# A change to a kernel

A Trainium2 kernel in raw Bass. Each change is traced through the code before it is run; then its result is given, and at the end why.

## The inputs

From the reference program:

~~~python
kernel_name = 'mk_seq_preln_d1_jaxref_r8_bb5e73'
~~~

The reference program's inputs, by name, type and shape:

~~~text
L0_attn_x: float32 [4, 1024, 128]
L0_attn_Wp: float32 [128, 128]
L0_attn_bp: float32 [128]
L0_attn_Wq: float32 [128, 128]
L0_attn_bq: float32 [128]
L0_attn_Wk: float32 [128, 128]
L0_attn_bk: float32 [128]
L0_attn_Wv: float32 [128, 128]
L0_attn_bv: float32 [128]
L0_attn_Wo: float32 [128, 128]
L0_attn_bo: float32 [128]
L0_ffn_shared_w1: float32 [512, 128]
L0_ffn_shared_b1: float32 [512]
L0_ffn_shared_w2: float32 [128, 512]
L0_ffn_shared_b2: float32 [128]
L0_ffn_router_w: float32 [8, 128]
L0_ffn_router_b: float32 [8]
L0_ffn_spec_w1: float32 [8, 512, 128]
L0_ffn_spec_b1: float32 [8, 512]
L0_ffn_spec_w2: float32 [8, 128, 512]
L0_ffn_spec_b2: float32 [8, 128]
~~~

## The kernel

This version passes the check below. Parts that the changes do not touch are left out, as marked.

~~~python
import concourse.bass as bass
from concourse import mybir
from contextlib import ExitStack
P = 128
BATCHES, SEQ, D = 4, 1024, 128
TOKENS = BATCHES * SEQ
HEADS = 16
HEAD_DIM = D // HEADS
NEIGH = 3
FF = 512
FC = FF // P
EXPERTS = 8
EPS = 1e-5
TB = SEQ // P
TILES = TOKENS // P
GROUPS = P // HEADS
GT = SEQ // GROUPS
SLOT = 512
SJ = SLOT // P
# ... lines 20 to 23 left out
SLOT_TILES = 2 * TOKENS // SLOT + EXPERTS - 1
PAD_TOKEN = 4 * TOKENS
SH_TILES = TOKENS // SLOT
def preln_local_attention_moe(nc, x, attn_w, bo, sw1_t, sb1, sw2_t, sb2, rb,
                              ew1_t, ew2_t, eb, out):
    fp32, fp32r = mybir.dt.float32, mybir.dt.float32r
    bf16, int32 = mybir.dt.bfloat16, mybir.dt.int32
    ALU = mybir.AluOpType
    ACT = mybir.ActivationFunctionType
    X = mybir.AxisListType.X
# ... lines 34 to 36 left out
    with ExitStack() as ctx:
        def sb(name, shape, dt=fp32):
            return ctx.enter_context(nc.sbuf_tensor(name, shape, dt))
        def sem(name):
            return ctx.enter_context(nc.semaphore(name))
        bank = [ctx.enter_context(nc.psum_tensor(f"bank{i}", [P, 512], fp32)) for i in range(8)]
        ident = sb("ident", [P, P])
        score_mask = sb("score_mask", [P, 2 * P - HEADS])
        expand = sb("expand", [P, GROUPS, P], fp32r)
        before = sb("before", [P, P], bf16)
# ... lines 47 to 54 left out
        at = [0]
# ... lines 56 to 65 left out
        x_all = sb("x_all", [P, TILES, D])
# ... lines 67 to 75 left out
        b_tile = sb("b_tile", [P, SLOT_TILES, FC + 1])
        sb1_sb = sb("sb1_sb", [P, FC])
        sb2_sb = sb("sb2_sb", [P, 1])
        raw = [sb(f"raw{i}", [P, FF]) for i in range(2)]
# ... lines 80 to 87 left out
        at = [0]
# ... lines 89 to 96 left out
        q_sb = piece(SEQ)
        k_sb = piece(SEQ + 2)
        v_sb = [piece(SEQ + 2) for _ in range(2)]
        prod = piece(NEIGH * SEQ).rearrange("p (n t) -> p n t", n=NEIGH)
# ... lines 101 to 103 left out
        at[0] = 0
# ... lines 105 to 110 left out
        passed_n = piece(SLOT_TILES * EXPERTS).rearrange("p (s e) -> p s e", e=EXPERTS)
        at[0] = 0
        y_back = [piece(2 * 4 * D).rearrange("p (t kd) -> p t kd", t=4) for _ in range(TILES // 4)]
        warm = sb("warm", [P, 8])
        st = sb("st", [P, TB, 6])
        mv = sb("mv", [P, TILES, 2])
        rstd = sb("rstd", [P, TILES])
        shift = sb("shift", [P, TILES])
        st2 = sb("st2", [P, TB, 6])
        mv2 = sb("mv2", [P, TB, 2])
# ... lines 121 to 127 left out
        p_hi = sb("p_hi", [P, NEIGH, GT], fp32r)
        p_lo = sb("p_lo", [P, NEIGH, GT], fp32r)
# ... lines 130 to 144 left out
        slot_expert = sb("slot_expert", [P, SLOT_TILES])
# ... lines 146 to 153 left out
        SH_OUT = 7
        scores_at = bank[2][:, 0:NEIGH * GT]
# ... lines 156 to 161 left out
        x_in = [sem(f"x_in{b}") for b in range(BATCHES)]
        w_in = sem("w_in")
        bias_in = sem("bias_in")
        raw_in = [sem(f"raw_in{i}") for i in range(2)]
        raw_hi = sem("raw_hi")
        raw_lo = sem("raw_lo")
        const_ready = sem("const_ready")
        pool_step, dve_step = sem("pool_step"), sem("dve_step")
# ... lines 170 to 172 left out
        stat1, norm1 = sem("stat1"), sem("norm1")
# ... lines 174 to 177 left out
        prod_done = sem("prod_done")
# ... lines 179 to 182 left out
        spread = sem("spread")
        weighted_v = sem("weighted_v")
        pow1, shift1_done = sem("pow1"), sem("shift1_done")
        pad_ready = sem("pad_ready")
        y_ready = sem("y_ready")
        resid = sem("resid")
# ... lines 189 to 197 left out
        scattered = [sem(f"scattered{c}") for c in range(BATCHES)]
        ends_known = sem("ends_known")
        tables = sem("tables")
        biases = sem("biases")
# ... lines 202 to 229 left out
            def link(ins):
                n[0] += 1
                ins.then_inc(signal, 1)
                eng.wait_ge(signal, n[0])
            return link
        def wait(eng, signal, value):
            if not isinstance(value, int) or value > 0:
                eng.wait_ge(signal, value)
        def steady(eng, first, last, step):
            assert first % 2 == 0 and (last - first) % 2 == 1
            with eng.Fori(0, (last - first + 1) // 2) as pair:
                for par in range(2):
                    step(eng, pair * 2 + (first + par), par, pair + first // 2)
        def pipeline(eng, tiles, ahead, behind, step, done=0):
            first, last = behind + behind % 2, tiles - 1 - ahead
            if (last - first) % 2 == 0:
                last -= 1
            for i in range(done - ahead, first):
                step(eng, i, i % 2, i // 2)
            steady(eng, first, last, step)
            for i in range(last + 1, tiles + behind):
                step(eng, i, i % 2, i // 2)
        def runs(i, back, tiles):
            return not isinstance(i, int) or 0 <= i - back < tiles
# ... lines 254 to 261 stand in the diff
            return weighted if c < BATCHES - 1 or half == 0 else prod_as_weighted
        def shared_tiles(b):
            return range((b - 2) * SEQ // SLOT, (b - 1) * SEQ // SLOT) if b >= 2 else ()
        SH_FIRST_LEFT = (BATCHES - 2) * SEQ // SLOT
        SH_ROOMY = SH_FIRST_LEFT + 1
        def sh_bank(i, c):
            return bank[c % 2] if i < SH_ROOMY else bank[(0, 1, 3, 4)[c]]
        def sh_hidden(i, c):
            return raw[c % 2][:, :] if i < SH_ROOMY else h_sb[:, c, :]
        def sh_yt(i):
            return raw[0][:, :] if i < SH_ROOMY else yt[i % 2]
        def sh_chunk_before(i, c):
            return FC * i + c - (1 if i < SH_ROOMY else c if i == SH_ROOMY else 3)
        def raw_piece(n):
            if n < 2:
                src, dst = (sw1_t, sw2_t)[n], sw
                e = None
            else:
                e = (n - 2) // 2
                src, dst = (ew1_t, ew2_t)[n % 2][e], w_all[:, e]
            dst = sw[:, :, :] if e is None else w_all[:, e, :, :]
            return src, dst[:, 2 * (n % 2), :], dst[:, 2 * (n % 2) + 1, :]
        @block.sync
        def _(sp):
            for b in range(BATCHES):
                sp.dma_start(x_all[:, b * TB:(b + 1) * TB, :],
                             x[b].rearrange("(t p) d -> p t d", p=P)).then_inc(x_in[b], 16)
                if b == 0:
                    sp.wait_ge(x_in[0], 16)
            for n in range(WEIGHT_PIECES):
                wait(sp, raw_lo, n - 1)
                src = raw_piece(n)[0]
                if n % 2:
                    sp.dma_start(raw[n % 2][:, :].rearrange("p (c d) -> p c d", c=FC),
                                 src.rearrange("(c p) d -> p c d", p=P)).then_inc(raw_in[n % 2], 16)
                else:
                    sp.dma_start(raw[n % 2][:, :], src).then_inc(raw_in[n % 2], 16)
# ... lines 299 to 307 left out
            sp.wait_ge(raw_lo, WEIGHT_PIECES)
            sp.wait_ge(sh.up, FC * SH_TILES)
            def load_weights(sp, i, par, half, layer):
                k = i + 1
                if runs(i, -1, SLOT_TILES):
                    e = sp.value_load(slot_w[0:1, bass.ds(k, 1)], min_val=0, max_val=EXPERTS - 1)
                    wait(sp, (ex.up, ex.down)[layer], FC * (k - 1))
# ... lines 315 to 318 left out
            def load_rows(sp, i, par, half):
                k = i + 2
                if runs(i, -2, SLOT_TILES):
                    wait(sp, ex.tin, k - 1)
                    wait(sp, ex.idx, k - 1)
# ... lines 324 to 343 left out
            for g in range(TILES // 4):
                sp.wait_ge(summed, g + 1)
                sp.dma_start(out_view(g), x_all[:, g * 4:(g + 1) * 4, :]).then_inc(out_done, 16)
            sp.wait_ge(out_done, 16 * (TILES // 4))
        @block.gpsimd
        def _(pool):
# ... lines 350 to 356 left out
            def add_bo(b):
                pool.wait_ge(norm1, b + 1)
                pool.wait_ge(w_in, W_LOADS)
                xb = x_all[:, b * TB:(b + 1) * TB, :]
                g.tensor_tensor(xb, xb, bo_bc[:, :].unsqueeze(1).to_broadcast([P, TB, D]), ALU.add)\
                    .then_inc(bo_added, 1)
# ... lines 363 to 368 stand in the diff
            def scale1(b):
                cols = slice(b * TB, (b + 1) * TB)
                pool.wait_ge(stat1, b + 1)
                link(g.tensor_scalar_add(rstd[:, cols], mv[:, cols, 1], EPS))
                g.tensor_tensor(rstd[:, cols], rstd[:, cols], half_neg[:, cols], ALU.pow).then_inc(pow1, 1)
            def products(b):
# ... lines 375 to 382 stand in the diff
                                 base=HEAD_DIM * (P - HEADS), pattern=[[-HEAD_DIM, 2 * P - HEADS]],
                                 channel_multiplier=1))
            link(g.affine_select(out=score_mask[:, :], in_=score_mask[:, :], compare_op=ALU.is_ge, fill=0.0,
                                 base=HEAD_DIM - 1 - HEAD_DIM * (P - HEADS),
                                 pattern=[[HEAD_DIM, 2 * P - HEADS]], channel_multiplier=-1))
            link(g.memset(expand_raw[:, :], 0.0))
            link(g.affine_select(out=expand_raw[:, :], in_=expand_raw[:, :], compare_op=ALU.not_equal,
                                 fill=1.0, base=0, pattern=[[-HEADS, GROUPS], [-1, HEADS], [0, HEAD_DIM]],
                                 channel_multiplier=1))
            link(g.tensor_copy(expand[:, :, :].rearrange("p g d -> p (g d)"), expand_raw[:, :]))
# ... lines 393 to 399 left out
            link(g.tensor_copy(base[:, :], region_start[:, :]))
            link(g.iota(slot_no[:, :], pattern=[[1, SLOT_TILES]], base=0, channel_multiplier=0,
                        allow_small_or_imprecise_dtypes=True))
# ... lines 403 to 409 stand in the diff
                if POOL_PRODUCTS <= b < BATCHES:
                    products(b)
                for _ in range(PIECES_AT[b]):
                    split_weights(next(pieces))
                if b >= 2:
# ... lines 415 to 417 left out
                    link(g.iota(rows[c % 2][:, :, D:D + 1], pattern=[[2 * P, TB], [0, 1]], base=2 * c * SEQ,
# ... lines 419 to 421 left out
                    if c == BATCHES - 1:
                        link(g.memset(pad_rows, 0.0))
                        link(g.memset(pad_rows[:, :, D:D + 1], float(PAD_TOKEN)))
                        g.memset(pad_rows[:, :, D + 1:D + 2], -1.0).then_inc(pad_ready, 1)
# ... lines 426 to 432 left out
            def put_tile(pool, i, par, half):
                k = i - 2
                if runs(i, 2, SLOT_TILES):
                    wait(pool, ex.y_out[par], (half - 1) * 16 * SJ)
                    pool.wait_ge(ex.idx, k + 1)
                    g.tensor_copy(y_row[par][:, :], y_rows[:, bass.ds(k * SJ, SJ)]).then_inc(ex.row, 1)
# ... lines 439 to 447 left out
            for g4 in range(TILES // 4):
                pool.wait_ge(scaled, g4 + 1)
                pool.wait_ge(second_in, g4 + 1)
                part = x_all[:, g4 * 4:(g4 + 1) * 4, :]
                g.tensor_tensor(part, y_back[g4][:, :, D:2 * D], part, ALU.add).then_inc(summed, 1)
        @block.scalar
        def _(act):
            a = nc.scalar
            act.dma_start(attn_sb[:, :], attn_w).then_inc(w_in, 16)
            act.dma_start(bo_bc[:, :], bo.rearrange("(a n) -> a n", a=1).to_broadcast([P, D])).then_inc(w_in, 16)
            act.dma_start(rb_bc[:, :], rb.rearrange("(a n) -> a n", a=1).to_broadcast([P, EXPERTS])).then_inc(w_in, 16)
# ... lines 459 to 461 left out
            def transposed2(act, a, c):
                if 0 <= c < BATCHES:
                    for j in range(2):
                        act.wait_ge(t2_ready, 2 * c + j + 1)
                        a.activation(xt_hi[:, c * SEQ + j * 512:c * SEQ + (j + 1) * 512], bank[5 + j][:, :],
                                     ACT.Copy).then_inc(xt_hi_done, 1)
# ... lines 468 to 474 stand in the diff
                    last = a.activation(dst[:, t, 0:D], x_all[:, b * TB + t, :], ACT.Identity,
                                        bias=sh[:, src_tile + t:src_tile + t + 1],
                                        scale=r[:, src_tile + t:src_tile + t + 1])
                last.then_inc(done, 1)
            def norm1_batch(b):
                wait(act, proj_ready, 8 * (b - 1) + 2 if b else 0)
                act.wait_ge(shift1_done, b + 1)
                norm(b, b * TB, rstd, shift, xn, norm1)
            def load_function(function):
                col = warm_uses[0]
                warm_uses[0] += 1
                a.activation(warm[:, col:col + 1], mv[:, 0, 0:1], function)
            warm_uses = [0]
            def shared_gelu(i):
                for c in range(FC):
                    n = FC * i + c
                    act.wait_ge(sh.up, n + 1)
                    if i != SH_ROOMY:
                        wait(act, sh.h_lo, sh_chunk_before(i, c))
                    if c == 0 and i < SH_ROOMY:
                        act.wait_ge(raw_lo, WEIGHT_PIECES)
                        wait(act, sh.tout, i)
                    bias = sb1_sb[:, c:c + 1]
                    a.activation(sh_hidden(i, c), sh_bank(i, c)[:, :], ACT.Gelu_apprx_tanh, bias=bias)
                    wait(act, sh.down, n - FC + 1)
                    a.activation(h_hi[:, c, :], sh_bank(i, c)[:, :], ACT.Gelu_apprx_tanh, bias=bias)\
                        .then_inc(sh.gelu, 1)
            def shared_out(i):
                act.wait_ge(sh.down, FC * (i + 1))
                wait(act, sh.tout, i - 1)
                a.activation(sh_yt(i), bank[SH_OUT][:, :], ACT.Identity, bias=sb2_sb[:, 0:1]).then_inc(sh.yt, 1)
            norm1_batch(0)
            act.wait_ge(comb_ready, 1)
            a.activation(wcomb[:, :], bank[0][:, 0:3 * D], ACT.Copy).then_inc(comb_w, 1)
            def evacuate(b, j):
# ... lines 510 to 512 left out
                if which == 0:
                    a.activation(dst, bank[j % 2][:, :], ACT.Copy).then_inc(proj_out, 1)
                else:
                    a.activation(dst, bank[j % 2][:, :], ACT.Identity, bias=bcomb[:, which - 1:which],
                                 scale=SCALE if which == 1 else 1.0).then_inc(proj_out, 1)
            def halo(b, buf, uses, done):
                act.wait_ge(proj_out, 8 * b + uses)
                a.activation(buf[:, 0:1], buf[:, SEQ:SEQ + 1], ACT.Copy)
                a.activation(buf[:, SEQ + 1:SEQ + 2], buf[:, 1:2], ACT.Copy).then_inc(done, 1)
            def exp_scores(c):
                act.wait_ge(shifted, c + 1)
                a.activation(soft[:, :, :], soft[:, :, :], ACT.Exp).then_inc(exps, 1)
            for b in range(BATCHES):
# ... lines 526 to 532 stand in the diff
                evacuate(b, 3)
                if b >= 1:
                    exp_scores(b - 1)
                evacuate(b, 4)
# ... lines 537 to 543 stand in the diff
                transposed2(act, a, b - 2)
                if b == 2:
                    act.wait_ge(bias_in, 16 * 3)
                for i in shared_tiles(b - 1)[1:]:
# ... lines 548 to 552 left out
                if b + 1 < BATCHES:
                    norm1_batch(b + 1)
                for i in shared_tiles(b)[:1]:
                    shared_out(i)
                for i in shared_tiles(b)[1:]:
# ... lines 558 to 565 stand in the diff
                shared_out(i - 1)
                shared_gelu(i)
                if i == SH_FIRST_LEFT:
                    transposed2(act, a, BATCHES - 1)
            shared_out(SH_TILES - 1)
            def slot_act(act, i, par, half):
                ph, tiles = ex, SLOT_TILES
                if runs(i, -1, tiles):
                    k = i + 1
                    act.wait_ge(ph.tin, k + 1)
                    wait(act, ph.up, FC * (k - 1))
                    a.activation(xs_hi[1 - par], bank[TIN][:, :], ACT.Copy).then_inc(ph.xs_hi, 1)
                if runs(i, 0, tiles):
                    for c in range(FC):
                        act.wait_ge(ph.up, FC * i + c + 1)
                        wait(act, ph.h_lo, FC * (i - 1) + c + 1)
                        if c in ACT_HIGH:
                            wait(act, ph.down, FC * (i - 1) + c + 1)
                        bias = b_tile[:, bass.ds(i, 1), c:c + 1].rearrange("p a b -> p (a b)")
                        last = a.activation(h_sb[:, c, :], bank[c][:, :], ACT.Gelu_apprx_tanh, bias=bias)
                        if c in ACT_HIGH:
                            last = a.activation(h_hi[:, c, :], bank[c][:, :], ACT.Gelu_apprx_tanh, bias=bias)
                        last.then_inc(ph.gelu, 1)
                if runs(i, 2, tiles):
                    k = i - 2
                    act.wait_ge(ph.tout, k + 1)
                    wait(act, ph.y_out[par], (half - 1) * 16 * SJ)
                    a.activation(y_sb[par], bank[TOUT][:, :].rearrange("p (j d) -> p j d", j=SJ), ACT.Copy)\
                        .then_inc(ph.y, 1)
                if runs(i, 1, tiles):
                    k = i - 1
                    act.wait_ge(ph.down, FC * i)
                    wait(act, ph.tout, k - 1)
# ... lines 599 to 605 stand in the diff
            for g in range(TILES // 4):
                act.wait_ge(y_in[g], 16)
                for t in range(4):
                    first = y_back[g][:, t, D:2 * D]
                    last = a.activation(first, first, ACT.Copy, scale=gate1[:, g * 4 + t:g * 4 + t + 1])
                last.then_inc(scaled, 1)
        @block.vector
# ... lines 613 to 632 stand in the diff
                v.scalar_tensor_tensor(shift[:, cols], mv[:, cols, 0], -1.0, rstd[:, cols], ALU.mult, ALU.mult)\
                    .then_inc(shift1_done, 1)
            stats1_batch(0)
            shift1(0)
            dve.wait_ge(comb_ready, 1)
            link(v.tensor_tensor(bcomb[:, :], bank[1][:, 0:3], bqkv_sb, ALU.add))
            v.tensor_scalar(bcomb[:, 0:1], bcomb[:, 0:1], SCALE, None, ALU.mult).then_inc(comb_b, 1)
            link(v.tensor_copy(rw_parts[:, 0, :], rw_sb))
            v.tensor_tensor(rw_parts[:, 1, :], rw_sb, rw_parts[:, 0, :].bitcast(fp32), ALU.subtract)\
                .then_inc(rw_split, 1)
# ... lines 643 to 650 stand in the diff
                s = scores_at.rearrange("p (n t) -> p n t", n=NEIGH)
                link(v.tensor_reduce(top[:, :], s.rearrange("p n t -> p t n"), X, ALU.max))
                v.tensor_tensor(soft[:, :, :], s, top[:, :].unsqueeze(1).to_broadcast([P, NEIGH, GT]),
                                ALU.subtract).then_inc(shifted, 1)
            def softmax(c):
                dve.wait_ge(exps, c + 1)
                link(v.tensor_reduce(inv[:, :], soft[:, :, :].rearrange("p n t -> p t n"), X, ALU.add))
                link(v.reciprocal(inv[:, :], inv[:, :]))
                v.tensor_tensor(soft[:, :, :], soft[:, :, :], inv[:, :].unsqueeze(1).to_broadcast([P, NEIGH, GT]),
                                ALU.mult).then_inc(probs, 1)
                dve.wait_ge(probs_hi, c + 1)
                v.tensor_tensor(p_lo[:, :, :], soft[:, :, :], p_hi[:, :, :].bitcast(fp32), ALU.subtract)\
                    .then_inc(probs_lo, 1)
            def products(b):
# ... lines 665 to 692 stand in the diff
                link(v.tensor_single_scalar(guess[:, :], rstd2[:, :].bitcast(int32), 1, ALU.arith_shift_right))
                link(v.tensor_scalar(rstd2[:, :].bitcast(int32), guess[:, :], -1.0, float(0x5f3759df),
                                     ALU.mult, ALU.add))
                for _ in range(3):
                    link(v.tensor_tensor(square[:, :], rstd2[:, :], rstd2[:, :], ALU.mult))
                    link(v.tensor_tensor(square[:, :], square[:, :], neg_half[:, :], ALU.mult))
                    link(v.scalar_tensor_tensor(rstd2[:, :], square[:, :], 1.5, rstd2[:, :], ALU.add, ALU.mult))
                link(v.scalar_tensor_tensor(shift2[:, :], mv2[:, :, 0], -1.0, rstd2[:, :], ALU.mult, ALU.mult))
                if c >= 2:
                    dve.wait_ge(scattered[c - 2], 16 * 2 * TB)
                    dve.wait_ge(t2_ready, 2 * (c - 1))
                for t in range(TB):
                    last = v.tensor_scalar(rows[c % 2][:, t, 0:D], x_all[:, c * TB + t, :], rstd2[:, t:t + 1],
                                           shift2[:, t:t + 1], ALU.mult, ALU.add)
                last.then_inc(norm2, 1)
                dve.wait_ge(norm2, c + 1)
# ... lines 709 to 716 left out
            def choose(c):
# ... lines 718 to 731 left out
                v.tensor_tensor(either[:, :, :], sel1[:, :, :], sel2[:, :, :], ALU.add).then_inc(chosen, 1)
                v.tensor_tensor(gap[:, c * TB:(c + 1) * TB], m2[:, :], m1[:, :], ALU.subtract).then_inc(gap_ready, 1)
            def place(c):
# ... lines 735 to 740 left out
                with nc.allow_low_precision(reason="row numbers are small integers"):
                    link(v.tensor_reduce(pos1[:, tiles], sel1[:, :, :], X, ALU.add))
                    v.tensor_reduce(pos2[:, tiles], sel2[:, :, :], X, ALU.add).then_inc(routed, 1)
                dve.wait_ge(routed, c + 1)
            def shared_split(i, chunks=range(FC)):
                for c in chunks:
                    n = FC * i + c
                    dve.wait_ge(sh.gelu, n + 1)
                    wait(dve, sh.down, n - FC + 1)
                    v.tensor_tensor(h_lo[:, c, :], sh_hidden(i, c), h_hi[:, c, :].bitcast(fp32),
                                    ALU.subtract).then_inc(sh.h_lo, 1)
            def shared_add(i):
                dve.wait_ge(sh.tout, i + 1)
                part = x_all[:, i * SJ:(i + 1) * SJ, :]
                v.tensor_tensor(part, bank[SH_OUT][:, :].rearrange("p (j d) -> p j d", j=SJ), part,
                                ALU.add).then_inc(sh.y, 1)
# ... lines 757 to 759 left out
            def slot_tables():
# ... lines 761 to 772 left out
                link(v.tensor_reduce(n_passed[:, :], passed_n, X, ALU.add))
                link(v.tensor_tensor(n_passed[:, :], slot_no[:, :], n_passed[:, :], ALU.subtract))
                link(v.tensor_scalar(row_of[:, :], slot_expert[:, :], float(REGION), None, ALU.mult))
                link(v.scalar_tensor_tensor(row_f[:, :], n_passed[:, :], float(SLOT), row_of[:, :],
                                            ALU.mult, ALU.add))
                link(v.tensor_scalar(slot_row[:, :], row_f[:, :], float(PAD_ROW), None, ALU.min))
                v.tensor_scalar(slot_w[:, :], slot_expert[:, :], float(EXPERTS - 1), None, ALU.min)\
                    .then_inc(tables, 1)
            def slot_biases():
                dve.wait_ge(bias_in, 16 * 3)
                link(v.tensor_tensor(passed, region_start[:, :].unsqueeze(1).to_broadcast(full),
                                     row_of[:, :].unsqueeze(2).to_broadcast(full), ALU.is_equal))
# ... lines 785 to 793 stand in the diff
                    shared_split(i, (2, 3))
                if b >= 1:
# ... lines 796 to 801 stand in the diff
                    weigh(b - 1, 0)
                if b >= 2:
                    choose(b - 2)
                for i in shared_tiles(b - 1)[1:]:
                    shared_add(i)
                for i in shared_tiles(b)[:1]:
                    shared_split(i)
                if b >= 2:
# ... lines 810 to 838 stand in the diff
            shared_add(SH_FIRST_LEFT)
            place(b)
            expert_ends()
            for i in range(SH_FIRST_LEFT + 1, SH_TILES):
# ... lines 843 to 851 stand in the diff
                    k, kpar = i + 1, 1 - par
                    dve.wait_ge(ph.rows_in[kpar], (half + par + 1) * 16)
                    v.scalar_tensor_tensor(y_rows[:, bass.ds(k * SJ, SJ)], xs[kpar][:, :, D + 1],
                                           slot_expert[:, bass.ds(k, 1)], xs[kpar][:, :, D],
                                           ALU.is_equal, ALU.add).then_inc(ph.idx, 1)
                    dve.wait_ge(ph.xs_hi, k + 1)
                    v.tensor_tensor(xs_lo[kpar], bank[TIN][:, :], xs_hi[kpar].bitcast(fp32),
                                    ALU.subtract).then_inc(ph.xs_lo, 1)
                if runs(i, 0, tiles):
                    for c in range(FC):
                        dve.wait_ge(ph.gelu, FC * i + c + 1)
                        wait(dve, ph.down, FC * (i - 1) + c + 1)
                        if c not in ACT_HIGH:
                            v.tensor_copy(h_hi[:, c, :], h_sb[:, c, :]).then_inc(ph.h_hi, 1)
                            dve.wait_ge(ph.h_hi, (FC - len(ACT_HIGH)) * i + c // 2 + 1)
                        v.tensor_tensor(h_lo[:, c, :], h_sb[:, c, :], h_hi[:, c, :].bitcast(fp32),
                                        ALU.subtract).then_inc(ph.h_lo, 1)
# ... lines 869 to 872 left out
            v.tensor_tensor(gate2[:, :], gate1[:, :], gap[:, :], ALU.mult).then_inc(gates, 1)
# ... lines 874 to 882 left out
        def _(pe):
# ... lines 884 to 889 left out
            def project(b, uses):
                for j in uses:
                    use = 8 * b + j
                    wait(pe, proj_out, use - 1)
                    wait(pe, sh.gelu, FC * sum(len(shared_tiles(o)) for o in range(b)) if j < 2 else 0)
                    to = bank[use % 2]
                    if j < 2:
# ... lines 897 to 899 left out
                        for t in range(4):
                            last = m.transpose(to[:, t * D:(t + 1) * D], xn[:, 4 * j + t, :], ident[:, :])
                    else:
                        if j == 2:
                            pe.wait_ge(comb_w, 1)
                            pe.wait_ge(proj_out, 8 * b + 2)
                        w = (j - 2) // 2
                        last = m.matmul(to[:, :], wcomb[:, w * D:(w + 1) * D], xnt[:, (j % 2) * 512:(j % 2 + 1) * 512],
# ... lines 908 to 934 stand in the diff
                        last = m.matmul(bank[5 + half][:, t * D:(t + 1) * D], weighted_at(c, half)[:, n, t * P:(t + 1) * P],
                                        wo_sb, start=(n == 0), stop=(n == NEIGH - 1))
                last.then_inc(y_ready, 1)
            def transpose2(c):
                pe.wait_ge(norm2, c + 1)
                pe.wait_ge(resid, 2 * (c + 1))
                for j in range(2):
                    for t in range(4):
                        last = m.transpose(bank[5 + j][:, t * D:(t + 1) * D], rows[c % 2][:, 4 * j + t, 0:D], ident[:, :])
                    last.then_inc(t2_ready, 1)
            def router(c):
                pe.wait_ge(xt_lo_done, 2 * (c + 1))
                pe.wait_ge(rw_split, 1)
                wait(pe, routed, c)
                for t in range(TB):
                    cols = slice((c * TB + t) * P, (c * TB + t + 1) * P)
                    to = logits_at[:, t, :, :]
                    m.matmul(to[:, :, :], xt_hi[:, cols], rw_parts[:, :, :], start=True, stop=False)
                    last = m.matmul(to[:, 0, :], xt_lo[:, cols], rw_parts[:, 0, :], start=False, stop=True)
                last.then_inc(logits, 1)
            def rank(c):
                pe.wait_ge(chosen, c + 1)
                to = ranks_at
                m.matmul(to, before[:, :], either[:, :, :], start=True, stop=False, skip_group_check=True)
                for back in range(1, TB):
                    m.matmul(to[:, back:, :], ones_bf[:, :], either[:, 0:TB - back, :], start=False,
                             stop=(back == TB - 1), skip_group_check=True)
                for t in range(TB):
# ... lines 963 to 976 stand in the diff
                    m.matmul(to, w[:, 0, :], xt_lo[:, cols], start=False, stop=False)
                    m.matmul(to, w[:, 1, :], xt_hi[:, cols], start=False, stop=True).then_inc(sh.up, 1)
            def shared_down(i):
                wait(pe, sh.y, i)
                for c in range(FC):
                    pe.wait_ge(sh.h_lo, FC * i + c + 1)
                    to, w = bank[SH_OUT][:, :], sw[:, :, c * P:(c + 1) * P]
                    m.matmul(to, w[:, 2, :], h_hi[:, c, :], start=(c == 0), stop=False)
                    m.matmul(to, w[:, 2, :], h_lo[:, c, :], start=False, stop=False)
                    m.matmul(to, w[:, 3, :], h_hi[:, c, :], start=False, stop=(c == FC - 1)).then_inc(sh.down, 1)
            def shared_back(i):
                pe.wait_ge(sh.yt, i + 1)
                for j in range(SJ):
                    last = m.transpose(bank[SH_OUT][:, j * P:(j + 1) * P], sh_yt(i)[:, j * P:(j + 1) * P], ident[:, :])
                last.then_inc(sh.tout, 1)
            for b in range(BATCHES):
# ... lines 993 to 995 left out
                for i in shared_tiles(b - 1)[1:]:
                    shared_down(i)
                if b >= 1:
                    spread_probs(b - 1, 0, (0, 1))
# ... lines 1000 to 1006 stand in the diff
                    shared_up(i)
                if b >= 2:
                    rank(b - 2)
                if b >= 1:
                    out_project(b - 1, 0)
                    spread_probs(b - 1, 1, (0, 1))
# ... lines 1013 to 1019 stand in the diff
                for i in shared_tiles(b)[1:]:
                    shared_up(i)
# ... lines 1022 to 1035 stand in the diff
            router(b)
            shared_back(SH_FIRST_LEFT)
            for i in range(SH_ROOMY, SH_TILES):
                shared_up(i)
                if i == SH_ROOMY:
                    rank(b)
                else:
                    shared_back(i - 1)
                shared_down(i)
            shared_back(SH_TILES - 1)
            def slot_pe(pe, i, par, half):
                ph, tiles = ex, SLOT_TILES
                if runs(i, -1, tiles):
                    k, kpar = i + 1, 1 - par
                    pe.wait_ge(ph.rows_in[kpar], (half + par + 1) * 16)
                    wait(pe, ph.xs_lo, k)
# ... lines 1052 to 1054 left out
                if runs(i, 0, tiles):
                    w, hi, lo = stage[par], xs_hi[par], xs_lo[par]
                    pe.wait_ge(ph.w_in[0][par], (half + 1) * 16)
                    pe.wait_ge(ph.xs_lo, i + 1)
                    for c in range(FC):
                        wait(pe, ph.gelu, FC * (i - 1) + c + 1)
# ... lines 1061 to 1063 left out
                        m.matmul(bank[c][:, :], w_lo, hi, start=False, stop=True).then_inc(ph.up, 1)
                if runs(i, 2, tiles):
                    pe.wait_ge(ph.yt, i - 1)
                    wait(pe, ph.y, i - 2)
# ... lines 1068 to 1070 left out
                if runs(i, 1, tiles):
                    k = i - 1
                    w = stage[1 - par]
                    pe.wait_ge(ph.w_in[1][1 - par], (half + par) * 16)
                    wait(pe, ph.yt, k)
                    for c in range(FC):
                        pe.wait_ge(ph.h_lo, FC * k + c + 1)
# ... lines 1078 to 1084 left out
def kernel(**inputs):
# ... lines 1086 to 1090 left out
    chunks = lambda a: np.ascontiguousarray(a.reshape(a.shape[:-1] + (-1, P)).swapaxes(-1, -2))
# ... lines 1092 to 1115 left out
~~~

## The check

Each version is built for the chip and then run in the instruction-level simulator with its race detector on. The run must end, and the outputs must be finite and agree with the reference within bounds. A version can fail by a data race, a semaphore race, a deadlock, NaN or inf, wrong values, a read of memory that it has not written, or a refusal by the build. The simulator fills memory that was never written with NaN and refuses most reads of bytes that still belong to an earlier tile.

## Change 1, to the kernel above

~~~diff
--- before.py
+++ after.py
@@ -254,8 +254,13 @@
         ACT_HIGH = (1, 3)
         WEIGHT_PIECES = 2 * (EXPERTS + 1)
         POOL_PRODUCTS = 1
-        PIECES_AT = [6, 12] + [0] * BATCHES
-        LAST = 2 * NEIGH * (BATCHES - 1)
+        DVE_PIECES = (4, 4)
+        PIECES_AT = [4, 6] + [0] * BATCHES
+        HALF_GROUPS = GROUPS // 2
+        LAST = GROUPS * (BATCHES - 1)
+        def neighbours_of(buf, first, n):
+            at = buf[:, first:first + n]
+            return bass.AP(tensor=at.tensor, offset=at.offset, ap=[list(at.ap[0]), [1, NEIGH], [1, n]])
         def spread_at(use):
             return bank[3 + use % 2] if use < LAST else bank[(3, 4, 0, 1)[(use - LAST) % 4]]
         def weighted_at(c, half):
@@ -363,6 +368,7 @@
             def split_weights(n):
                 _, hi, lo = raw_piece(n)
                 pool.wait_ge(raw_in[n % 2], 16 * (n // 2 + 1))
+                pool.wait_ge(raw_lo, n)
                 g.tensor_tensor(hi, raw[n % 2][:, :], one[:, :].to_broadcast([P, FF]), ALU.mult).then_inc(raw_hi, 1)
                 pool.wait_ge(raw_hi, n + 1)
                 g.tensor_tensor(lo, raw[n % 2][:, :], hi.bitcast(fp32), ALU.subtract).then_inc(raw_lo, 1)
@@ -375,8 +381,8 @@
                 pool.wait_ge(proj_out, 8 * b + 6)
                 pool.wait_ge(halo_k, b + 1)
                 pool.wait_ge(scores, b)
-                for n in range(NEIGH):
-                    g.tensor_tensor(prod[:, n, :], q_sb, k_sb[:, n:n + SEQ], ALU.mult).then_inc(prod_done, 1)
+                g.tensor_tensor(prod, q_sb.unsqueeze(1).to_broadcast([P, NEIGH, SEQ]), neighbours_of(k_sb, 0, SEQ),
+                                ALU.mult).then_inc(prod_done, 1)
             scale1(0)
             link(g.memset(score_mask[:, :], 1.0))
             link(g.affine_select(out=score_mask[:, :], in_=score_mask[:, :], compare_op=ALU.is_ge, fill=0.0,
@@ -403,7 +409,7 @@
             g.memset(ends[:, :, :], 0.0).then_inc(const_ready, 1)
             for b in range(1, BATCHES):
                 scale1(b)
-            pieces = iter(range(WEIGHT_PIECES))
+            pieces = iter(range(sum(DVE_PIECES), WEIGHT_PIECES))
             for b in range(BATCHES + 2):
                 if b < BATCHES:
                     add_bo(b)
@@ -468,7 +474,7 @@
             def probs_high(act, a, c):
                 if 0 <= c < BATCHES:
                     act.wait_ge(probs, c + 1)
-                    wait(act, spread, 2 * NEIGH * c)
+                    wait(act, spread, GROUPS * c)
                     a.activation(p_hi[:, :, :], soft[:, :, :], ACT.Copy).then_inc(probs_hi, 1)
             def norm(b, src_tile, r, sh, dst, done):
                 for t in range(TB):
@@ -526,7 +532,7 @@
                 wait(act, y_ready, 2 * (b - 1))
                 evacuate(b, 0)
                 evacuate(b, 1)
-                wait(act, prod_done, NEIGH * b)
+                wait(act, prod_done, b)
                 if b == 0:
                     act.wait_ge(comb_b, 1)
                 evacuate(b, 2)
@@ -537,7 +543,7 @@
                 evacuate(b, 5)
                 halo(b, k_sb, 6, halo_k)
                 probs_high(act, a, b - 1)
-                wait(act, weighted_v, 2 * NEIGH * (b - 1))
+                wait(act, weighted_v, GROUPS * (b - 1))
                 evacuate(b, 6)
                 evacuate(b, 7)
                 halo(b, v_sb[b % 2], 8, halo_v)
@@ -558,8 +564,8 @@
                     shared_gelu(i)
                 if b >= 2:
                     load_function(ACT.Exp)
+            exp_scores(BATCHES - 1)
             transposed2(act, a, BATCHES - 2)
-            exp_scores(BATCHES - 1)
             probs_high(act, a, BATCHES - 1)
             load_function(ACT.Gelu_apprx_tanh)
             for i in range(SH_FIRST_LEFT, SH_TILES):
@@ -599,7 +605,7 @@
                     a.activation(yt[1 - par], bank[DOWN][:, :], ACT.Identity,
                                  bias=b_tile[:, bass.ds(k, 1), FC:FC + 1].rearrange("p a b -> p (a b)")).then_inc(ph.yt, 1)
             slot_act(act, -1, 1, -1)
-            act.wait_ge(biases, 1)
+            act.wait_ge(biases, FC + 1)
             pipeline(act, SLOT_TILES, 1, 2, slot_act, done=1)
             a.activation(gap[:, :], gap[:, :], ACT.Exp).then_inc(gap_exp, 1)
             act.wait_ge(gates, 1)
@@ -613,20 +619,15 @@
         def _(dve):
             v = nc.vector
             link = chain(dve, dve_step)
-            def stats(b, buf, out_mv, done):
+            def stats1_batch(b):
+                dve.wait_ge(x_in[b], 16)
                 for t in range(TB):
-                    last = v.bn_stats(buf[:, t, :], x_all[:, b * TB + t, :])
+                    last = v.bn_stats(st[:, t, :], x_all[:, b * TB + t, :])
                 link(last)
                 for t in range(TB):
-                    last = v.bn_aggr(out_mv[:, t, :], buf[:, t, :])
-                if done is None:
-                    link(last)
-                else:
-                    last.then_inc(done, 1)
-                    dve.wait_ge(done, b + 1)
-            def stats1_batch(b):
-                dve.wait_ge(x_in[b], 16)
-                stats(b, st, mv[:, b * TB:(b + 1) * TB, :], stat1)
+                    last = v.bn_aggr(mv[:, b * TB + t, :], st[:, t, :])
+                last.then_inc(stat1, 1)
+                dve.wait_ge(stat1, b + 1)
             def shift1(b):
                 cols = slice(b * TB, (b + 1) * TB)
                 dve.wait_ge(pow1, b + 1)
@@ -643,8 +644,6 @@
             for b in range(1, BATCHES):
                 stats1_batch(b)
             dve.wait_ge(const_ready, 1)
-            for b in range(1, BATCHES):
-                shift1(b)
             def softmax_shift(c):
                 dve.wait_ge(scores, c + 1)
                 wait(dve, probs_lo, c)
@@ -665,28 +664,33 @@
                 dve.wait_ge(proj_out, 8 * b + 6)
                 dve.wait_ge(halo_k, b + 1)
                 wait(dve, scores, b)
-                for n in range(NEIGH):
-                    v.tensor_tensor(prod[:, n, :], q_sb, k_sb[:, n:n + SEQ], ALU.mult).then_inc(prod_done, 1)
+                v.tensor_tensor(prod, q_sb.unsqueeze(1).to_broadcast([P, NEIGH, SEQ]), neighbours_of(k_sb, 0, SEQ),
+                                ALU.mult).then_inc(prod_done, 1)
             def weigh(c, half):
                 dve.wait_ge(halo_v, c + 1)
-                for n in range(NEIGH):
-                    use = (2 * c + half) * NEIGH + n
+                for k in range(HALF_GROUPS):
+                    use = GROUPS * c + HALF_GROUPS * half + k
                     dve.wait_ge(spread, use + 1)
                     if c < BATCHES - 1 or half == 0:
                         wait(dve, y_ready, 2 * c + half)
-                    v.tensor_tensor(weighted_at(c, half)[:, n, :], spread_at(use)[:, :],
-                                    v_sb[c % 2][:, n + half * 512:n + (half + 1) * 512], ALU.mult)\
+                    v.tensor_tensor(weighted_at(c, half)[:, :, k * GT:(k + 1) * GT],
+                                    spread_at(use)[:, 0:NEIGH * GT].rearrange("p (n t) -> p n t", n=NEIGH),
+                                    neighbours_of(v_sb[c % 2], (HALF_GROUPS * half + k) * GT, GT), ALU.mult)\
                         .then_inc(weighted_v, 1)
-            def residual(c):
+            def residual(c, j):
                 dve.wait_ge(bo_added, c + 1)
-                for j in range(2):
-                    dve.wait_ge(y_ready, 2 * c + j + 1)
-                    part = x_all[:, c * TB + 4 * j:c * TB + 4 * j + 4, :]
-                    v.tensor_tensor(part, bank[5 + j][:, :].rearrange("p (t d) -> p t d", d=D), part, ALU.add)\
-                        .then_inc(resid, 1)
-                dve.wait_ge(resid, 2 * (c + 1))
-            def stats2(c):
-                stats(c, st2, mv2, None)
+                dve.wait_ge(y_ready, 2 * c + j + 1)
+                part = x_all[:, c * TB + 4 * j:c * TB + 4 * j + 4, :]
+                v.tensor_tensor(part, bank[5 + j][:, :].rearrange("p (t d) -> p t d", d=D), part, ALU.add)\
+                    .then_inc(resid, 1)
+                dve.wait_ge(resid, 2 * c + j + 1)
+                for t in range(4 * j, 4 * j + 4):
+                    last = v.bn_stats(st2[:, t, :], x_all[:, c * TB + t, :])
+                if j == 1:
+                    link(last)
+                    for t in range(TB):
+                        last = v.bn_aggr(mv2[:, t, :], st2[:, t, :])
+                    link(last)
             def norm2_batch(c):
                 link(v.tensor_scalar(rstd2[:, :], mv2[:, :, 1], EPS, None, ALU.add))
                 link(v.tensor_scalar(neg_half[:, :], rstd2[:, :], -0.5, None, ALU.mult))
@@ -785,9 +789,20 @@
                 for part in range(FC + 1):
                     link(v.tensor_tensor(passed_n, passed, b_all[:, :, part].unsqueeze(1).to_broadcast(full),
                                          ALU.mult))
-                    link(v.tensor_reduce(b_tile[:, :, part], passed_n, X, ALU.add))
-                v.tensor_copy(slot_expert[:, :], slot_expert[:, :]).then_inc(biases, 1)
+                    v.tensor_reduce(b_tile[:, :, part], passed_n, X, ALU.add).then_inc(biases, 1)
+                    dve.wait_ge(biases, part + 1)
+            for b in range(1, BATCHES):
+                shift1(b)
+            def split_weights(n):
+                _, hi, lo = raw_piece(n)
+                dve.wait_ge(raw_in[n % 2], 16 * (n // 2 + 1))
+                v.tensor_copy(hi, raw[n % 2][:, :]).then_inc(raw_hi, 1)
+                dve.wait_ge(raw_hi, n + 1)
+                v.tensor_tensor(lo, raw[n % 2][:, :], hi.bitcast(fp32), ALU.subtract).then_inc(raw_lo, 1)
             for b in range(BATCHES):
+                if b == 0:
+                    for n in range(DVE_PIECES[0]):
+                        split_weights(n)
                 if b >= 1:
                     softmax_shift(b - 1)
                 for i in shared_tiles(b - 1)[1:]:
@@ -796,6 +811,9 @@
                     softmax(b - 1)
                 if b < POOL_PRODUCTS:
                     products(b)
+                if b == 0:
+                    for n in range(DVE_PIECES[0], sum(DVE_PIECES)):
+                        split_weights(n)
                 if b >= 2:
                     transposed2(b - 2)
                 if b >= 1:
@@ -810,29 +828,27 @@
                     place(b - 2)
                 if b >= 1:
                     weigh(b - 1, 1)
-                    residual(b - 1)
-                    stats2(b - 1)
-                if b == BATCHES - 1:
-                    norm2_batch(b - 1)
+                    residual(b - 1, 0)
+                    residual(b - 1, 1)
                 for i in shared_tiles(b)[1:]:
                     shared_split(i, (0, 1))
-                if 1 <= b < BATCHES - 1:
+                if b >= 1:
                     norm2_batch(b - 1)
                 for i in shared_tiles(b)[:1]:
                     shared_add(i)
             b = BATCHES - 1
             softmax_shift(b)
+            shared_split(SH_FIRST_LEFT - 1, (2, 3))
             transposed2(b - 1)
-            shared_split(SH_FIRST_LEFT - 1, (2, 3))
             softmax(b)
             weigh(b, 0)
             weigh(b, 1)
+            shared_add(SH_FIRST_LEFT - 1)
+            residual(b, 0)
             choose(b - 1)
-            residual(b)
+            residual(b, 1)
             place(b - 1)
-            stats2(b)
             norm2_batch(b)
-            shared_add(SH_FIRST_LEFT - 1)
             shared_split(SH_FIRST_LEFT)
             transposed2(b)
             choose(b)
@@ -843,9 +859,10 @@
                 shared_split(i)
                 if i == SH_FIRST_LEFT + 1:
                     slot_tables()
-                shared_add(i)
-                if i == SH_FIRST_LEFT + 1:
-                    slot_biases()
+                if i > SH_ROOMY:
+                    shared_add(i - 1)
+            shared_add(SH_TILES - 1)
+            slot_biases()
             def slot_dve(dve, i, par, half):
                 ph, tiles = ex, SLOT_TILES
                 if runs(i, -1, tiles):
@@ -908,27 +925,24 @@
                                         start=True, stop=True)
                     last.then_inc(proj_ready, 1)
             def score(b):
-                pe.wait_ge(prod_done, NEIGH * (b + 1))
+                pe.wait_ge(prod_done, b + 1)
                 wait(pe, shifted, b)
-                for n in range(NEIGH):
-                    for grp in range(GROUPS):
-                        off = P - HEADS - HEADS * grp
-                        last = m.matmul(scores_at[:, n * GT:(n + 1) * GT], score_mask[:, off:off + P],
-                                        prod[:, n, grp * GT:(grp + 1) * GT], start=(grp == 0), stop=(grp == GROUPS - 1))
+                for grp in range(GROUPS):
+                    off = P - HEADS - HEADS * grp
+                    last = m.matmul(scores_at, score_mask[:, off:off + P], prod[:, :, grp * GT:(grp + 1) * GT],
+                                    start=(grp == 0), stop=(grp == GROUPS - 1))
                 last.then_inc(scores, 1)
-            def spread_probs(c, half, neighbours=range(NEIGH)):
+            def spread_probs(c, half, groups=range(HALF_GROUPS)):
                 pe.wait_ge(probs_lo, c + 1)
-                for n in neighbours:
-                    use = (2 * c + half) * NEIGH + n
-                    wait(pe, weighted_v, use - 1 if c < BATCHES - 1 else min(use - 1, 2 * NEIGH * c + max(0, use - 2 * NEIGH * c - 3)))
-                    for k in range(4):
-                        to = spread_at(use)[:, k * GT:(k + 1) * GT]
-                        mask = expand[:, 4 * half + k, :]
-                        m.matmul(to, mask, p_hi[:, n, :], start=True, stop=False)
-                        last = m.matmul(to, mask, p_lo[:, n, :], start=False, stop=True)
-                    last.then_inc(spread, 1)
+                for k in groups:
+                    use = GROUPS * c + HALF_GROUPS * half + k
+                    wait(pe, weighted_v, use - 1 if use < LAST else max(LAST, use - 3))
+                    to = spread_at(use)[:, 0:NEIGH * GT]
+                    mask = expand[:, HALF_GROUPS * half + k, :]
+                    m.matmul(to, mask, p_hi[:, :, :], start=True, stop=False)
+                    m.matmul(to, mask, p_lo[:, :, :], start=False, stop=True).then_inc(spread, 1)
             def out_project(c, half):
-                pe.wait_ge(weighted_v, (2 * c + half + 1) * NEIGH)
+                pe.wait_ge(weighted_v, (2 * c + half + 1) * HALF_GROUPS)
                 wait(pe, xt_lo_done, 2 * (c - 1) + half + 1 if c else 0)
                 for t in range(4):
                     for n in range(NEIGH):
@@ -963,14 +977,14 @@
                     last = m.matmul(counts_at, ones_bf[:, :], either[:, t, :],
                                     start=(t == 0), stop=(t == TB - 1), skip_group_check=True)
                 last.then_inc(ranks, 1)
-            def shared_up(i):
+            def shared_up(i, chunks=range(FC)):
                 pe.wait_ge(xt_lo_done, i + 1)
                 if i == 0:
                     pe.wait_ge(raw_lo, 2)
                 b = i * SLOT // SEQ + 2
                 pe.wait_ge(proj_out, 8 * min(b + 1, BATCHES))
                 cols = slice(i * SLOT, (i + 1) * SLOT)
-                for c in range(FC):
+                for c in chunks:
                     wait(pe, sh.gelu, sh_chunk_before(i, c))
                     to, w = sh_bank(i, c)[:, :], sw[:, :, c * P:(c + 1) * P]
                     m.matmul(to, w[:, 0, :], xt_hi[:, cols], start=True, stop=False)
@@ -1000,7 +1014,7 @@
                 if b >= 2:
                     router(b - 2)
                 if b >= 1:
-                    spread_probs(b - 1, 0, (2,))
+                    spread_probs(b - 1, 0, (2, 3))
                 for i in shared_tiles(b - 1)[1:]:
                     shared_back(i)
                 for i in shared_tiles(b)[:1]:
@@ -1013,7 +1027,7 @@
                 for i in shared_tiles(b)[:1]:
                     shared_down(i)
                 if b >= 1:
-                    spread_probs(b - 1, 1, (2,))
+                    spread_probs(b - 1, 1, (2, 3))
                     out_project(b - 1, 1)
                 for i in shared_tiles(b)[:1]:
                     shared_back(i)
@@ -1022,14 +1036,14 @@
                 score(b)
             b = BATCHES - 1
             transpose2(b - 1)
+            shared_down(SH_FIRST_LEFT - 1)
             router(b - 1)
+            shared_back(SH_FIRST_LEFT - 1)
             for half in range(2):
                 spread_probs(b, half)
             for half in range(2):
                 out_project(b, half)
             rank(b - 1)
-            shared_down(SH_FIRST_LEFT - 1)
-            shared_back(SH_FIRST_LEFT - 1)
             shared_up(SH_FIRST_LEFT)
             transpose2(b)
             shared_down(SH_FIRST_LEFT)
~~~

### Trace

1. Diff inventory, in order.
- Constants: `DVE_PIECES=(4,4)`, `PIECES_AT=[4,6,0..]`, `LAST=GROUPS*3=24`, helper `neighbours_of`.
- Pool: `split_weights` gains a wait on `raw_lo`; `products` becomes one op; `pieces` starts at 8.
- ACT: counts on `spread`, `prod_done`, `weighted_v`; `exp_scores(3)` moves before `transposed2(2)`; `biases` wait becomes 5.
- DVE: statistics inlined (`st`, `st2`, `mv2`); `weigh` per group; `residual` per half; `slot_biases` counts 5 and moves to the end; eight weight pieces; tail reordered, with a later `shared_add`.
- PE: `score` and `spread_probs` on 384 columns; `shared_up` gets `chunks`; `shared_down(3)` and `shared_back(3)` move earlier.

2. Weight pieces. There are 18: DVE takes 0..7, Pool 8..17 (4+6=10), so the iterator does not run dry. Do two engines raising `raw_hi` and `raw_lo` make an ambiguous wait? Pool's first piece, n=8, does `pool.wait_ge(raw_lo, n)` with 8, which needs all eight DVE increments, and each DVE lo follows its `raw_hi` wait. All DVE increments thus precede Pool's. SP loads piece n after `wait(sp, raw_lo, n - 1)`: n=2 needs 1 and n=9 needs 8, so piece n-2 has been read. `raw_in` at n=8 is 16*5=80, the fifth load of raw[0]. No ambiguity.

3. Can DVE stall Pool in a circle? `shift1(1..3)` still runs before the batch loop, as Pool does every `scale1` before any piece. `products(0)` needs `proj_out` 6 and `halo_k` 1, from PE and ACT, which need normalised batch 0 and the combined weights and bias (`comb_w`, `comb_b`). Pool waits for raw_lo 8, but DVE needs nothing from Pool's later work by then. No circle.

4. Products and scores. `neighbours_of(k_sb, 0, SEQ)` is [partition],[1,3],[1,1024]; its last element is 2+1023=1025 of 1026, and all bytes come from the evacuations and the halo. `q_sb` is broadcast to [P,3,1024], a source repeat. `prod_done` is now one per batch: ACT waits b before overwriting q, PE waits b+1. Pool's batch 1 waits `scores` 1, after DVE's increment. In `score`, each group multiplies `prod[:, :, grp*128:(grp+1)*128]`, 3x128=384 columns, into the 384 columns of `scores_at`, fp32, inside one bank. The output pattern is flat while the moving operand is 3-D; element counts agree and order is n then t, matching `s`. Whether the builder insists on equal ranks is not shown; the counts agree.

5. Spread and weigh. use = 8c+4·half+k. Uses 0,1,2 go to banks 3,4,3; use 2 waits weighted_v 1, the consumer of use 0. At c=3, use 24 is bank 3, last holder 22, and max(24,21)=24 covers it. Use 28 returns to bank 3 and waits 25, which is use 24 consumed; use 31 (bank 1) waits 28, consumption of 27. Banks 0 and 1 at uses 26 and 27 were last read by gelu of tile 3; `shared_down(3)`, now before them on PE, waits h_lo 16, which follows sh.gelu 16. The bank is free.
Group 7 reads v from 7*128=896 to 896+2+127=1025, in range. Each group writes 128 columns for three n, so four groups fill 512; `out_project` waits (2c+half+1)*4. ACT waits 8(b-1) before rewriting `v_sb[b % 2]`, the last of batch b-2. `p_hi` is rewritten after spread 8c. These counts agree. The only PSUM operand of `weigh` is the spread bank.

6. Half-batch statistics. j=0 writes st2[0..3], j=1 writes st2[4..7] and links its last op before `bn_aggr`. Could the first half be unfinished? The Trainium skill on VectorE says its queue is strict FIFO and warns that a read directly after a write can be stale; here the linked last statistic lies between, and in the base the same single link followed eight. `bn_aggr` links before `norm2_batch`. x_all is read after `resid` reaches 2c+j+1. Old mv2 is last read by the linked `shift2` op. Closed by those waits.

7. Tail ordering. PE: score(3), transpose2(2), shared_down(3), router(2), shared_back(3), spread. Does `shared_down(3)` hang? It needs sh.y 3, given by `shared_add(2)` at the end of DVE's loop, and h_lo 16 from `shared_split(3,(2,3))`, now before `transposed2(2)`. That split needs gelu 16; ACT gelu chunk 3 needs h_lo 14, given by chunks 0,1. transpose2(2) needs norm2 3, given after that first split. `shared_back(3)` needs sh.yt 4; ACT reaches `shared_out(3)` after exp, transposed2(2) and `probs_high(3)`. The last needs softmax(3), which needs exps and DVE's transposed2(2), none depending on the spread. So PE proceeds.
DVE then weighs, adds tile 3 (tout 4 done), residual(3,0) at y_ready 7, and choose(2) at logits 3. PE's rank(2) follows both out_projects, so place(2) is fed.

8. Late shared_add. i=5 adds nothing; i=6 splits, then adds 5. shared_down(6) waits sh.y 6; split(6) needs sh.down only through 24 and gelu(6), whose ACT predecessor `shared_out(5)` needs sh.down 24. Thus split(6) precedes no blocked work. At i=7, split(7) needs sh.down through 28, issued after add(5); shared_down(7) waits add(6). The final add(7) follows shared_back(7). No cycle, and bank 7 stays protected by `sh.y`.

9. `slot_biases`. Five parts each raise `biases` and wait part+1, so `passed_n` is not rewritten under its reader; ACT waits 5 before reading `b_tile`. It now runs while SP may already load slot stages after sh.up 32. Could `passed` or `passed_n` share bytes with those stages? Left-out allocation lines decide. `passed_n` is the last piece before `at[0] = 0`, and `y_back`, which overlays it, is filled only late in the kernel. Pieces of one group do not overlap. No printed line shows a conflict. The removed self-copy of `slot_expert` produced no new bytes.

10. Weighing. The riskiest new access is the spread into banks 0 and 1 at uses 26 and 27, closed by h_lo 16 in `shared_down(3)`. Remaining exposure is the hidden layout behind the later `slot_biases` and the flat matmul outputs. The printed lines give no certain fault, so the forecast is a clean run.

Verdict before the run: it passes the check (chance of passing: 80 in 100).

### Result

The version passed the check.

## Why change 1 passed

A near version failed with a data race:

~~~text
RaceCondition: Single-core race (core 0)
READ(slot_expert) without proper synchronization with prior op WRITE(slot_expert) which is DVE instruction #471, but this READ is only synchronized with DVE instructions through #470.
Prior Instruction I-2508 : DVE TensorCopy wait:S[dve_step]>=185 out=[dt.float32@slot_expert_set:[[23, 128], [1, 23]]] in=[dt.float32@slot_expert_set:[[23, 128], [1, 23]]]  update:S[biases]++1
[cut]
~~~

From that version to this one:

~~~diff
--- before.py
+++ after.py
@@ -606,5 +606,5 @@
                                  bias=b_tile[:, bass.ds(k, 1), FC:FC + 1].rearrange("p a b -> p (a b)")).then_inc(ph.yt, 1)
             slot_act(act, -1, 1, -1)
-            act.wait_ge(biases, 1)
+            act.wait_ge(biases, FC + 1)
             pipeline(act, SLOT_TILES, 1, 2, slot_act, done=1)
             a.activation(gap[:, :], gap[:, :], ACT.Exp).then_inc(gap_exp, 1)
@@ -790,6 +790,6 @@
                     link(v.tensor_tensor(passed_n, passed, b_all[:, :, part].unsqueeze(1).to_broadcast(full),
                                          ALU.mult))
-                    link(v.tensor_reduce(b_tile[:, :, part], passed_n, X, ALU.add))
-                v.tensor_copy(slot_expert[:, :], slot_expert[:, :]).then_inc(biases, 1)
+                    v.tensor_reduce(b_tile[:, :, part], passed_n, X, ALU.add).then_inc(biases, 1)
+                    dve.wait_ge(biases, part + 1)
             for b in range(1, BATCHES):
                 shift1(b)
~~~

The place most easily broken is the hand-over from `slot_biases()` to `slot_dve`. The change moves `slot_biases()` behind `shared_add(SH_TILES - 1)`, so no shared-tile work stands between them. `slot_dve` reads `slot_expert[:, bass.ds(k, 1)]` after a wait on `ph.rows_in`, which does not count DVE's own work.

The near version ended `slot_biases` with `v.tensor_copy(slot_expert[:, :], slot_expert[:, :]).then_inc(biases, 1)`. That is DVE #471. It waited `dve_step` >= 185, and the reader was covered only through #470. DVE never waited on `biases`. The reader is not named; it is likely the `scalar_tensor_tensor` in `slot_dve`.

In the passing version nothing in `slot_biases` writes `slot_expert`. Each reduction raises `biases`, and `dve.wait_ge(biases, part + 1)` orders it; ACT waits `FC + 1` = 5.

The original kernel also had the copy, but tiles 6 and 7 followed it. The `dve.wait_ge(sh.tout, i + 1)` in their `shared_add` depends, through PE and ACT, on `sh.h_lo` increments that DVE issued after the copy.

The rule, a same-engine read after a write on DVE needs synchronization of its own, such as a semaphore, comes from the message and from the Trainium skill's VectorE page. The copy rewrote equal values, so harm on a chip is doubtful; not run.

The trace in hindsight. The forecast was right. 

Step 9 decided the point only in part. It recounted five increments and ACT's wait for 5 correctly. Of the self-copy it said only that it "produced no new bytes"; it did not ask what the copy, as a late write, would do to the read in `slot_dve` once `slot_biases` moved to the end. So the real risk was never tested, though the new waits and the removal of the copy were both noted.

The result settles, for the check, the doubts left open: the flat matmul output in step 4 and the overlap of `passed_n` with slot stages in step 9, which rested on left-out allocation lines. The spread into banks 0 and 1 named in step 10 closes on its stated count.

To carry over. When a block that ends in a signalling write is moved next to a reader on the same engine, check that the engine itself waits for that last write. Waits in the code that used to stand between may have been the only protection.
